# Mixture-of-experts gates spread over the partitions by DRAM round trip and broadcast DMA instead of selector matmuls

A Trainium2 kernel in raw Bass, reviewed for correctness before it was run.

## The reference

~~~python
import numpy as np
import jax
import jax.numpy as jnp
def _softmax(x, axis=-1):
    return jax.nn.softmax(x, axis=axis)
def _gelu(x):
    return jax.nn.gelu(x, approximate=True)
def _silu(x):
    return jax.nn.silu(x)
def _sigmoid(x):
    return jax.nn.sigmoid(x)
def _layernorm(x, axis=-1, eps=1e-05):
    m = jnp.mean(x, axis=axis, keepdims=True)
    v = jnp.var(x, axis=axis, keepdims=True)
    return (x - m) / jnp.sqrt(v + eps)
def _scatter_add(tgt, idx, src, axis=0):
    return tgt.at[idx].add(src)
def _segment_sum(src, seg, n):
    return jax.ops.segment_sum(src, seg, n)
kernel_name = 'mk_seq_postln_d1_jaxref_r8_f0b7d1'
def setup_inputs(seed: int=0):
    np.random.seed(seed)
    _w = jnp.asarray
    def _L0_attn_setup():
        import jax, jax.numpy as jnp
        import numpy as np
        def _sin_rpe(Lq, d_model, dtype):
            inv_freq = 1.0 / 10000.0 ** (jnp.arange(0, d_model, 2, dtype=jnp.float32) / d_model)
            pos = jnp.arange(-(Lq - 1), Lq, dtype=jnp.float32)
            ang = pos[:, None] * inv_freq[None, :]
            emb = jnp.zeros((2 * Lq - 1, d_model), dtype=jnp.float32)
            emb = emb.at[:, 0::2].set(jnp.sin(ang)).at[:, 1::2].set(jnp.cos(ang))
            return emb.astype(dtype)
        def _rel_shift(x):
            B, H, Lq, Lr = x.shape
            xp = jnp.concatenate([jnp.zeros((B, H, Lq, 1), x.dtype), x], axis=-1)
            xp = xp.reshape(B, H, Lr + 1, Lq)
            return xp[:, :, 1:].reshape(B, H, Lq, Lr)[..., Lr - Lq:]
        key = jax.random.key(seed)
        ks = jax.random.split(key, 7)
        B, Lq, D, H = (1, 256, 128, 16)
        d_head = D // H
        s = 0.02
        return {'w': jax.random.normal(ks[0], (B, Lq, D), jnp.float32), 'Wq': jax.random.normal(ks[1], (D, D), jnp.float32) * s, 'Wk': jax.random.normal(ks[2], (D, D), jnp.float32) * s, 'Wv': jax.random.normal(ks[3], (D, D), jnp.float32) * s, 'Wr': jax.random.normal(ks[4], (D, D), jnp.float32) * s, 'u_bias': jax.random.normal(ks[5], (H, d_head), jnp.float32) * 0.02, 'v_bias': jax.random.normal(ks[6], (H, d_head), jnp.float32) * 0.02}
    _L0_attn_in = _L0_attn_setup()
    def _L0_ffn_setup():
        import jax, jax.numpy as jnp
        import numpy as np
        key = jax.random.key(seed)
        ks = jax.random.split(key, 7)
        B, N, D, F, E = (4, 256, 128, 512, 8)
        s_in = 1.0 / np.sqrt(D)
        s_ff = 1.0 / np.sqrt(F)
        return {'x': jax.random.normal(ks[0], (B, N, D), dtype=jnp.float32), 'Wg': jax.random.normal(ks[1], (D, E), dtype=jnp.float32) * s_in, 'bg': jnp.zeros((E,), dtype=jnp.float32), 'W1': jax.random.normal(ks[2], (E, D, F), dtype=jnp.float32) * s_in, 'b1': jnp.zeros((E, F), dtype=jnp.float32), 'W2': jax.random.normal(ks[3], (E, F, D), dtype=jnp.float32) * s_ff, 'b2': jnp.zeros((E, D), dtype=jnp.float32)}
    _L0_ffn_in = _L0_ffn_setup()
    _d = {'L0_attn_w': _L0_attn_in['w'], 'L0_attn_Wq': _L0_attn_in['Wq'], 'L0_attn_Wk': _L0_attn_in['Wk'], 'L0_attn_Wv': _L0_attn_in['Wv'], 'L0_attn_Wr': _L0_attn_in['Wr'], 'L0_attn_u_bias': _L0_attn_in['u_bias'], 'L0_attn_v_bias': _L0_attn_in['v_bias'], 'L0_ffn_Wg': _L0_ffn_in['Wg'], 'L0_ffn_bg': _L0_ffn_in['bg'], 'L0_ffn_W1': _L0_ffn_in['W1'], 'L0_ffn_b1': _L0_ffn_in['b1'], 'L0_ffn_W2': _L0_ffn_in['W2'], 'L0_ffn_b2': _L0_ffn_in['b2']}
    _x0 = _d['L0_attn_w']
    _d['L0_attn_w'] = jax.random.normal(jax.random.fold_in(jax.random.key(seed), 1), (16, 256, 128), dtype=_x0.dtype)
    del _x0
    return _d
def reference(L0_attn_w, L0_attn_Wq, L0_attn_Wk, L0_attn_Wv, L0_attn_Wr, L0_attn_u_bias, L0_attn_v_bias, L0_ffn_Wg, L0_ffn_bg, L0_ffn_W1, L0_ffn_b1, L0_ffn_W2, L0_ffn_b2):
    def _L0_attn_ref(w, Wq, Wk, Wv, Wr, u_bias, v_bias):
        import jax, jax.numpy as jnp
        import numpy as np
        def _sin_rpe(Lq, d_model, dtype):
            inv_freq = 1.0 / 10000.0 ** (jnp.arange(0, d_model, 2, dtype=jnp.float32) / d_model)
            pos = jnp.arange(-(Lq - 1), Lq, dtype=jnp.float32)
            ang = pos[:, None] * inv_freq[None, :]
            emb = jnp.zeros((2 * Lq - 1, d_model), dtype=jnp.float32)
            emb = emb.at[:, 0::2].set(jnp.sin(ang)).at[:, 1::2].set(jnp.cos(ang))
            return emb.astype(dtype)
        def _rel_shift(x):
            B, H, Lq, Lr = x.shape
            xp = jnp.concatenate([jnp.zeros((B, H, Lq, 1), x.dtype), x], axis=-1)
            xp = xp.reshape(B, H, Lr + 1, Lq)
            return xp[:, :, 1:].reshape(B, H, Lq, Lr)[..., Lr - Lq:]
        B, Lq, D = w.shape
        H, d_head = u_bias.shape
        scale = 1.0 / np.sqrt(d_head).astype(np.float32)
        r = _sin_rpe(Lq, D, w.dtype)
        q = (w @ Wq.T).reshape(B, Lq, H, d_head).transpose(0, 2, 1, 3)
        k = (w @ Wk.T).reshape(B, Lq, H, d_head).transpose(0, 2, 1, 3)
        v = (w @ Wv.T).reshape(B, Lq, H, d_head).transpose(0, 2, 1, 3)
        rp = (r @ Wr.T).reshape(2 * Lq - 1, H, d_head).transpose(1, 0, 2)
        AC = jnp.einsum('bhid,bhjd->bhij', q + u_bias[None, :, None, :], k)
        BD = jnp.einsum('bhid,hjd->bhij', q + v_bias[None, :, None, :], rp)
        BD = _rel_shift(BD)
        attn = jax.nn.softmax((AC + BD) * scale, axis=-1)
        out = jnp.einsum('bhij,bhjd->bhid', attn, v)
        return out.transpose(0, 2, 1, 3).reshape(B, Lq, D)
    def _L0_ffn_ref(x, Wg, bg, W1, b1, W2, b2):
        import jax, jax.numpy as jnp
        import numpy as np
        TOP_K = 2
        gate_scores = jax.nn.softmax(x @ Wg + bg, axis=-1)
        topk_scores, topk_idx = jax.lax.top_k(gate_scores, TOP_K)
        h = jax.nn.relu(jnp.einsum('bnd,edf->ebnf', x, W1) + b1[:, None, None, :])
        eo = jnp.einsum('ebnf,efd->ebnd', h, W2) + b2[:, None, None, :]
        eo_bne = jnp.transpose(eo, (1, 2, 0, 3))
        gathered = jnp.take_along_axis(eo_bne, topk_idx[..., None], axis=2)
        output = jnp.sum(topk_scores[..., None] * gathered, axis=2)
        return output
    x = L0_attn_w
    x = _layernorm(x + _L0_attn_ref(x, L0_attn_Wq, L0_attn_Wk, L0_attn_Wv, L0_attn_Wr, L0_attn_u_bias, L0_attn_v_bias), axis=-1)
    x = _layernorm(x + _L0_ffn_ref(x, L0_ffn_Wg, L0_ffn_bg, L0_ffn_W1, L0_ffn_b1, L0_ffn_W2, L0_ffn_b2), axis=-1)
    return x
_drawn_inputs = setup_inputs
def setup_inputs(seed=0):
    import zlib
    import numpy as np
    out = dict(_drawn_inputs(seed))
    spreads = {'L0_ffn_bg': (0.0, 0.1), 'L0_ffn_b1': (0.0, 0.275), 'L0_ffn_b2': (0.0, 0.1)}
    factors = {'L0_attn_Wq': 8.0,
     'L0_attn_Wk': 8.0,
     'L0_attn_Wr': 8.0,
     'L0_attn_u_bias': 8.0,
     'L0_attn_v_bias': 24.028}
    for name, (base, spread) in spreads.items():
        noise = np.random.default_rng([zlib.crc32(name.encode()), seed]).standard_normal(out[name].shape)
        drawn = base * np.exp(spread * noise) if base else spread * noise
        out[name] = jnp.asarray(drawn.astype(out[name].dtype))
    for name, factor in factors.items():
        out[name] = (out[name] * factor).astype(out[name].dtype)
    return out
~~~

## The kernel before

This version passed the check below.

Parts that the change does not touch are left out, as marked.

~~~python
from contextlib import ExitStack
import numpy as np
import concourse.bass as bass
from concourse import mybir
F32 = mybir.dt.float32
F32R = mybir.dt.float32r
ALU = mybir.AluOpType
ACT = mybir.ActivationFunctionType
AX = mybir.AxisListType
P = 128
B, L, D = 16, 256, 128
H = 16
DH = D // H
E, F = 8, 512
FC = F // P
TOK = B * L
SCALE = 1.0 / float(np.sqrt(np.float32(DH)))
EPS = 1e-5
NHI = 8
HALF = 2
LO = 16
SHIFT = HALF * LO
NREL = L + SHIFT
REL_PAD = 2 * L
GB = 2
GS = 2 * GB
NG = B // GB
STEP_TILES = 4
UNIT_STEPS = LO // STEP_TILES
PAIR = 2
PAIRS = H // PAIR
PAIR_UNITS = PAIR * HALF
PAIR_STEPS = PAIR_UNITS * UNIT_STEPS
STEPS = PAIRS * PAIR_STEPS
VG = 4
VQ = B // VG
VE = DH + 1
VW = 32
PV_LAG = UNIT_STEPS + 1
OUT_LAG = PV_LAG + UNIT_STEPS
TAIL = PV_LAG + 1
POOL_LOADS = 9
TILES = TOK // P
CHUNK = 512
CHUNKS = TOK // CHUNK
CT = CHUNK // P
HN = E * FC
def attention_moe_kernel(nc, w_tok, wT, WqT, WkT, WvT, WrT, u_bias, v_bias, sin_low, sin_up, ident_in, order_in,
                         sel_in, Wg, bg, W1, b1T, W2, b2, out):
    with ExitStack() as whole:
        def sem(name):
            return whole.enter_context(nc.semaphore(name))
        def alloc(stack, name, shape, dt=F32):
            return stack.enter_context(nc.sbuf_tensor(name, shape, dt))
        def psum(stack, name, shape):
            return stack.enter_context(nc.psum_tensor(name, shape, F32))
        q_rel_dram = nc.dram_tensor("q_rel_dram", [D, HALF, NHI, 2, B, 2, LO], F32).ap()
        q_key_dram = nc.dram_tensor("q_key_dram", [D, HALF, B, NHI, 2, LO], F32).ap()
        key_dram = nc.dram_tensor("key_dram", [D, B, 2 * L], F32).ap()
        rel_table = nc.dram_tensor("rel_dram", [D, 2, 2, REL_PAD], F32)
        rel_dram = rel_table.ap()
        rel_windows = bass.AP(rel_table, 0, [[DH * 4 * REL_PAD, H], [SHIFT, NHI], [REL_PAD, DH * 4], [1, NREL]])
        attn = alloc(whole, "attn", [P, TILES, D])
        x_sb = alloc(whole, "x_sb", [P, TILES, D])
        ident = alloc(whole, "ident", [P, P])
        att = ExitStack()
        v_all = alloc(att, "v_all", [P, TILES, H, DH + 1])
        q_rel = alloc(att, "q_rel", [P, HALF, NHI, B, 2, LO], F32R)
        q_key = alloc(att, "q_key", [P, HALF, NHI, B, 2, LO], F32R)
# ... lines 70 to 88 left out
        C_LOADS = 9
        STORES = 2
        with ExitStack() as st:
# ... lines 92 to 119 left out
            def _(sp):
# ... lines 121 to 127 left out
                sp.dma_start(sins[:, 1, :], sin_up).then_inc(c_loaded, 16)
                sp.dma_start(ident[:], ident_in).then_inc(c_loaded, 16)
                for c in range(4):
                    part = slice(c * 1024, (c + 1) * 1024)
# ... lines 132 to 157 left out
            def _(pe):
                pe.wait_ge(c_loaded, 16 * C_LOADS)
                for c in range(NG):
# ... lines 161 to 164 left out
                    if c >= 2:
                        pe.wait_ge(q_full, c - 1)
                    nc.tensor.matmul(q_ps[:, slot, :], wq_sb[:], cols, start=True, stop=True).then_inc(q_done, 1)
                    if c >= 2:
                        pe.wait_ge(k_full, c - 1)
                    nc.tensor.matmul(k_ps[:, slot, :], wk_sb[:], cols, start=True, stop=True).then_inc(k_done, 1)
                    if c >= 2:
                        pe.wait_ge(v_copied, c - 1)
# ... lines 173 to 181 left out
            def _(act):
                act.wait_ge(biases_scaled, 1)
                for c in range(NG):
# ... lines 185 to 195 left out
                    act.wait_ge(k_done, c + 1)
                    nc.scalar.copy(full_k[:, slot], k_ps[:, slot, :].rearrange("p (b i) -> p b i", b=GB)).then_inc(
                        k_full, 1)
                    act.wait_ge(q_full, c + 1)
# ... lines 200 to 203 left out
                    for half in range(HALF):
                        nc.scalar.copy(stage_q[:, slot, half, :, :, 0, :], key_view(slot, half))
                    nc.scalar.copy(stage_k[:, slot, :, 0, :], full_k[:, slot]).then_inc(high_done, 1)
                    if c == 0:
                        act.wait_ge(rel_done, 1)
                        nc.scalar.copy(rel_stage[:, :, 0, :], rel_ps[:]).then_inc(rel_high, 1)
            @block.vector
            def _(dve):
                nc.vector.memset(full_v[:, :, :, L:L + SHIFT], 0.0)
                nc.vector.memset(v_all[:, :, :, DH:DH + 1], 1.0)
                dve.wait_ge(c_loaded, 16 * C_LOADS)
                nc.vector.tensor_scalar(bias[:, 2:4], bias[:, 0:2], SCALE, None, ALU.mult).then_inc(biases_scaled, 1)
                for c in range(NG):
                    slot = c % 2
# ... lines 218 to 228 left out
                    nc.vector.tensor_tensor(stage_k[:, slot, :, 1, :], full_k[:, slot],
                                            stage_k[:, slot, :, 0, :].bitcast(F32),
                                            ALU.subtract).then_inc(low_done, 1)
                    if c == 0:
                        dve.wait_ge(rel_high, 1)
                        nc.vector.tensor_tensor(rel_stage[:, :, 1, :], rel_ps[:],
                                                rel_stage[:, :, 0, :].bitcast(F32),
                                                ALU.subtract).then_inc(rel_low, 1)
            @block.gpsimd
            def _(pool):
# ... lines 239 to 260 left out
        Q_LOADED = 16 * (NHI + B)
        HEAD_LOADED = 16 * 2
        with ExitStack() as st:
# ... lines 264 to 323 left out
            def _(pool):
# ... lines 325 to 327 left out
                def values(pair, first):
                    for hd in range(PAIR):
# ... lines 330 to 337 left out
                        nc.gpsimd.tensor_tensor(v_head[:, hd, :, VE:2 * VE], v_full[:],
                                                v_head[:, hd, :, 0:VE].bitcast(F32),
                                                ALU.subtract).then_inc(v_ready, 1)
                values(0, True)
                with pool.Fori(1, PAIRS) as pair:
                    values(pair, False)
            @block.tensor
            def _(pe):
# ... lines 346 to 374 left out
                def turn_out(pair, k, at):
# ... lines 376 to 380 left out
                    nc.tensor.transpose(ot_ps[:, q * VG:(q + 1) * VG, :].rearrange("p g x -> p (g x)"), o_sb[:],
                                        ident[:]).then_inc(o_turned, 1)
                def values(pair, k, at):
                    v = k - PV_LAG
# ... lines 385 to 421 left out
            def _(dve):
                def low_parts(pair, k, c):
                    v = k - 1
                    dve.wait_ge(turned_high, pair * (2 * PAIR_STEPS) + (2 * v + c + 1))
                    high, low = turned_views(v // UNIT_STEPS, v, c)
                    nc.vector.tensor_tensor(low, t_ps[:, c], high.bitcast(F32), ALU.subtract).then_inc(turned_low, 1)
                def step(pair, k, at):
                    if at < STEPS:
                        dve.wait_ge(scores_done, pair * PAIR_STEPS + (k + 1))
                        nc.vector.tensor_reduce(neg_max[:, k % 2, :], s_ps[:, k % 2], axis=AX.X, op=ALU.max,
                                                negate=True).then_inc(max_done, 1)
                    if 1 <= at <= STEPS:
                        for c in range(2):
# ... lines 435 to 445 left out
                    if out:
                        dve.wait_ge(o_turned, pair * PAIR_STEPS + (n + 1) * UNIT_STEPS)
                        nc.vector.tensor_copy(low_sums[:], ot_ps[:, :, VE:2 * VE]).then_inc(low_moved, 1)
                        dve.wait_ge(low_moved, pair * PAIR_UNITS + (n + 1))
                        nc.vector.tensor_tensor(sums[:], ot_ps[:, :, 0:VE], low_sums[:], ALU.add).then_inc(summed, 1)
                        dve.wait_ge(summed, pair * PAIR_UNITS + (n + 1))
                        nc.vector.reciprocal(recip[:], sums[:, :, DH]).then_inc(recip_done, 1)
# ... lines 453 to 455 left out
                        nc.vector.tensor_tensor(dst, sums[:, :, 0:DH], recip[:].unsqueeze(2).to_broadcast([P, B, DH]),
                                                ALU.mult).then_inc(o_scaled, 1)
                each_step(dve, step)
            @block.scalar
            def _(act):
                def step(pair, k, at):
                    if 1 <= at <= STEPS:
                        v = k - 1
                        unit = v // UNIT_STEPS
                        for c in range(2):
# ... lines 466 to 468 left out
                            high, low = turned_views(unit, v, c)
                            nc.scalar.copy(high, t_ps[:, c]).then_inc(turned_high, 1)
                    if at < STEPS:
                        act.wait_ge(max_done, pair * PAIR_STEPS + (k + 1))
# ... lines 473 to 490 left out
        w1_high = sem("w1_high")
        w2_loaded = sem("w2_loaded")
        w2_high = sem("w2_high")
        logits_done = sem("logits_done")
        shifted = sem("shifted")
        exp_gates = sem("exp_gates")
        gates_split = sem("gates_split")
        g_turned = sem("g_turned")
        g_copied = sem("g_copied")
        MORE = 6
        ffn = ExitStack()
        w2h = alloc(ffn, "w2h", [P, E, FC, D], F32R)
        w2l = alloc(ffn, "w2l", [P, E, FC, D], F32R)
        w1h = alloc(ffn, "w1h", [P, E, F], F32R)
        w1l = alloc(ffn, "w1l", [P, E, F], F32R)
        b1_sb = alloc(ffn, "b1_sb", [P, HN])
        xh = alloc(ffn, "xh", [P, TOK], F32R)
        xl = alloc(ffn, "xl", [P, TOK], F32R)
        gT = alloc(ffn, "gT", [2 * E, TOK], F32R)
        sel = alloc(ffn, "sel", [2 * E, E, P], F32R)
        b2_sb = alloc(ffn, "b2_sb", [2 * E, D])
        with ExitStack() as st:
            w1_sb = alloc(st, "w1_sb", [P, E, F])
            w2_sb = alloc(st, "w2_sb", [P, E, FC, D])
            sel_raw = alloc(st, "sel_raw", [2 * E, E, P])
            wg_sb = alloc(st, "wg_sb", [P, E])
            bg_sb = alloc(st, "bg_sb", [P, E])
            order = alloc(st, "order", [P, E])
            stats = alloc(st, "stats", [P, TILES, 6])
            mv = alloc(st, "mv", [P, TILES, 2])
            var = alloc(st, "var", [P, TILES])
            root = alloc(st, "root", [P, TILES])
            rstd = alloc(st, "rstd", [P, TILES])
            xfull = alloc(st, "xfull", [P, 2, CT, P])
            logit = alloc(st, "logit", [P, TILES, E])
            gate = alloc(st, "gate", [P, TILES, E])
            red = alloc(st, "red", [P, TILES])
            rest = alloc(st, "rest", [P, TILES, E])
            keep = alloc(st, "keep", [P, TILES, E])
            picked = alloc(st, "picked", [P, 2, TILES, E])
            place = alloc(st, "place", [P, TILES, E])
            gate_split = alloc(st, "gate_split", [P, TILES, E, 2])
            xt_ps = psum(st, "xt_ps", [P, 4, CT, P])
            l_ps = psum(st, "l_ps", [P, 512])
            g_ps = psum(st, "g_ps", [2 * E, 2, CHUNK])
            block = st.enter_context(nc.Block())
            @block.sync
            def _(sp):
                sp.wait_ge(x_loaded, 16)
                sp.dma_start(wg_sb[:], Wg).then_inc(more_loaded, 16)
                sp.dma_start(bg_sb[:], bg.partition_broadcast(P)).then_inc(more_loaded, 16)
                sp.dma_start(order[:], order_in).then_inc(more_loaded, 16)
                sp.dma_start(sel_raw[:], sel_in).then_inc(more_loaded, 16)
                sp.dma_start(b1_sb[:], b1T).then_inc(more_loaded, 16)
                sp.dma_start(b2_sb[:], b2).then_inc(more_loaded, 16)
                sp.dma_start(w1_sb[:], W1.rearrange("e d f -> d e f")).then_inc(w1_loaded, 16)
                sp.dma_start(w2_sb[:], W2.rearrange("e (c p) d -> p e c d", p=P)).then_inc(w2_loaded, 16)
            @block.gpsimd
            def _(pool):
                pool.wait_ge(w1_loaded, 16)
                nc.gpsimd.tensor_copy(w1h[:], w1_sb[:]).then_inc(w1_high, 1)
                pool.wait_ge(w1_high, 1)
                nc.gpsimd.tensor_tensor(w1l[:], w1_sb[:], w1h[:].bitcast(F32), ALU.subtract)
                pool.wait_ge(w2_loaded, 16)
                nc.gpsimd.tensor_copy(w2h[:], w2_sb[:]).then_inc(w2_high, 1)
                pool.wait_ge(w2_high, 1)
                nc.gpsimd.tensor_tensor(w2l[:], w2_sb[:], w2h[:].bitcast(F32), ALU.subtract)
            @block.vector
            def _(dve):
                links = [0]
                def link(ins):
                    links[0] += 1
                    ins.then_inc(chain, 1)
                    dve.wait_ge(chain, links[0])
                def spread(row):
                    return row.unsqueeze(2).to_broadcast([P, TILES, E])
                def moments(c):
# ... lines 568 to 574 left out
                    link(last)
                    nc.vector.tensor_scalar(var[:, tiles], mv[:, tiles, 1], EPS, None, ALU.add).then_inc(var_ready, 1)
                def normalise(c):
                    tiles = slice(c * CT, (c + 1) * CT)
# ... lines 579 to 584 left out
                def low_part(c):
                    dve.wait_ge(x_high, c + 1)
                    dve.wait_ge(x_copied, c + 1)
                    cols = slice(c * CHUNK, (c + 1) * CHUNK)
                    nc.vector.tensor_tensor(xl[:, cols], xfull[:, c % 2].rearrange("p a b -> p (a b)"),
                                            xh[:, cols].bitcast(F32), ALU.subtract).then_inc(x_low, 1)
                dve.wait_ge(x_loaded, 16)
                for c in range(CHUNKS + 2):
                    if c < CHUNKS:
                        moments(c)
                    if 1 <= c <= CHUNKS:
                        normalise(c - 1)
                    if c >= 2:
                        low_part(c - 2)
                dve.wait_ge(more_loaded, 16 * MORE)
                nc.vector.tensor_copy(sel[:], sel_raw[:])
                dve.wait_ge(logits_done, CHUNKS)
                link(nc.vector.tensor_tensor(logit[:], l_ps[:, 0:TILES * E].rearrange("p (t e) -> p t e", e=E),
                                             bg_sb[:].unsqueeze(1).to_broadcast([P, TILES, E]), ALU.add))
                link(nc.vector.tensor_reduce(red[:], logit[:], axis=AX.X, op=ALU.max))
                nc.vector.tensor_tensor(logit[:], logit[:], spread(red[:]), ALU.subtract).then_inc(shifted, 1)
                dve.wait_ge(exp_gates, 1)
                link(nc.vector.tensor_reduce(red[:], gate[:], axis=AX.X, op=ALU.add))
                link(nc.vector.reciprocal(red[:], red[:]))
                link(nc.vector.tensor_tensor(gate[:], gate[:], spread(red[:]), ALU.mult))
                for n in range(2):
                    source = rest if n else gate
                    link(nc.vector.tensor_reduce(red[:], source[:], axis=AX.X, op=ALU.max))
                    link(nc.vector.tensor_tensor(place[:], source[:], spread(red[:]), ALU.is_equal))
                    link(nc.vector.scalar_tensor_tensor(place[:], place[:], -float(E),
                                                        order[:].unsqueeze(1).to_broadcast([P, TILES, E]),
                                                        ALU.mult, ALU.add))
                    link(nc.vector.tensor_reduce(red[:], place[:], axis=AX.X, op=ALU.min))
                    link(nc.vector.tensor_tensor(picked[:, n], place[:], spread(red[:]), ALU.is_equal))
                    if n == 0:
                        link(nc.vector.scalar_tensor_tensor(rest[:], picked[:, 0], -2.0, gate[:], ALU.mult, ALU.add))
                link(nc.vector.tensor_tensor(keep[:], picked[:, 0], picked[:, 1], ALU.add))
                link(nc.vector.tensor_tensor(gate[:], gate[:], keep[:], ALU.mult))
                link(nc.vector.tensor_copy(gate_split[:, :, :, 0].bitcast(F32R), gate[:]))
                nc.vector.tensor_tensor(gate_split[:, :, :, 1], gate[:], gate_split[:, :, :, 0],
                                        ALU.subtract).then_inc(gates_split, 1)
            @block.scalar
            def _(act):
                def take_root(c):
                    act.wait_ge(var_ready, c + 1)
                    tiles = slice(c * CT, (c + 1) * CT)
                    nc.scalar.activation(root[:, tiles], var[:, tiles], ACT.Sqrt).then_inc(root_done, 1)
                for c in range(2):
                    take_root(c)
                for c in range(CHUNKS):
                    if c + 2 < CHUNKS:
                        take_root(c + 2)
                    act.wait_ge(x_turned, c + 1)
# ... lines 638 to 640 left out
                    nc.scalar.copy(xh[:, c * CHUNK:(c + 1) * CHUNK],
                                   xt_ps[:, c % 4].rearrange("p a b -> p (a b)")).then_inc(x_high, 1)
                    nc.scalar.copy(xfull[:, c % 2], xt_ps[:, c % 4]).then_inc(x_copied, 1)
                act.wait_ge(shifted, 1)
                nc.scalar.activation(gate[:], logit[:], ACT.Exp).then_inc(exp_gates, 1)
                for c in range(CHUNKS):
                    act.wait_ge(g_turned, c + 1)
                    nc.scalar.copy(gT[:, c * CHUNK:(c + 1) * CHUNK], g_ps[:, c % 2, :]).then_inc(g_copied, 1)
            @block.tensor
            def _(pe):
                def logits(c):
                    pe.wait_ge(x_copied, c + 1)
                    for t in range(CT):
                        n = c * CT + t
                        last = nc.tensor.matmul(l_ps[:, n * E:(n + 1) * E], xfull[:, c % 2, t, :], wg_sb[:],
                                                start=True, stop=True)
                    last.then_inc(logits_done, 1)
                pe.wait_ge(more_loaded, 16 * MORE)
                for c in range(CHUNKS):
                    pe.wait_ge(normed, c + 1)
                    if c >= 4:
                        pe.wait_ge(x_high, c - 3)
                        pe.wait_ge(x_copied, c - 3)
                    for t in range(CT):
                        last = nc.tensor.transpose(xt_ps[:, c % 4, t, :], x_sb[:, CT * c + t, :], ident[:])
                    last.then_inc(x_turned, 1)
                    if c:
                        logits(c - 1)
                logits(CHUNKS - 1)
                pe.wait_ge(gates_split, 1)
                for c in range(CHUNKS):
                    if c >= 2:
                        pe.wait_ge(g_copied, c - 1)
                    for t in range(CT):
                        last = nc.tensor.transpose(g_ps[:, c % 2, t * P:(t + 1) * P],
                                                   gate_split[:, CT * c + t].rearrange("p e l -> p (e l)"), ident[:])
                    last.then_inc(g_turned, 1)
        h_done = sem("h_done")
        h_gated = sem("h_gated")
        h_relu_done = sem("h_relu_done")
        h_low_done = sem("h_low_done")
        h_used = sem("h_used")
        gate_spread = sem("gate_spread")
        gate_read = sem("gate_read")
        y_copied = sem("y_copied")
        y_turned = sem("y_turned")
        y_read = sem("y_read")
        chain4 = sem("chain4")
        var4 = sem("var4")
        root4 = sem("root4")
        out_ready = sem("out_ready")
        out_stored = [sem(f"out_stored{i}") for i in range(2)]
        LAGH = 3
        COPY_AT = 4
        TURN_AT = 8
        NORM_AT = 12
        ROOT_AT = 16
        SCALE_AT = 20
        LINKS = 3
        with ExitStack() as st:
            h_sb = alloc(st, "h_sb", [P, 4, CHUNK])
            h_full = alloc(st, "h_full", [P, 2, CHUNK])
            h_high = alloc(st, "h_high", [P, 4, CHUNK], F32R)
            h_low = alloc(st, "h_low", [P, 4, CHUNK], F32R)
            gate_sb = alloc(st, "gate_sb", [P, 2, CHUNK])
            y_sb = alloc(st, "y_sb", [P, CHUNK])
            z_sb = alloc(st, "z_sb", [P, CT, D])
            out_sb = alloc(st, "out_sb", [P, 2, CT, D])
            stats4 = alloc(st, "stats4", [P, CT, 6])
            mv4 = alloc(st, "mv4", [P, CT, 2])
            var_sb = alloc(st, "var_sb", [P, CT])
            root_sb = alloc(st, "root_sb", [P, CT])
            rstd_sb = alloc(st, "rstd_sb", [P, CT])
            pause = alloc(st, "pause", [P, 1])
            h_ps = psum(st, "h_ps", [P, 4, CHUNK])
            y_ps = psum(st, "y_ps", [P, 2, CHUNK])
            spread_ps = psum(st, "spread_ps", [P, CHUNK])
            yt_ps = psum(st, "yt_ps", [P, CT, P])
            block = st.enter_context(nc.Block())
            def each_chunk(eng, chunk):
                for s in range(2):
                    chunk(0, s, s > 0, True)
                with eng.Fori(1, CHUNKS // 2) as pair:
                    for s in range(2):
                        chunk(pair, s, True, True)
                chunk(CHUNKS // 2, 0, True, False)
            @block.tensor
            def _(pe):
                def chunk(pair, s, before, now):
                    c = pair * 2 + s
                    cols = bass.ds(c * CHUNK, CHUNK)
                    for n in range(HN):
                        if now:
                            e = n // FC
                            spread = 0 if n == 0 else e + 1 if n % FC == 1 and e < E - 1 else None
                            part = slice((n % FC) * P, (n % FC + 1) * P)
                            if before or n >= 4:
                                pe.wait_ge(h_gated, c * HN + (n - 3))
                            if spread is not None and (before or spread):
                                pe.wait_ge(gate_read, c * E + spread)
                            if n == LAGH and (not isinstance(c, int) or c >= 2):
                                pe.wait_ge(y_copied, c - 1)
                            o = h_ps[:, n % 4, :]
                            nc.tensor.matmul(o, w1h[:, e, part], xh[:, cols], start=True, stop=False)
                            nc.tensor.matmul(o, w1h[:, e, part], xl[:, cols], start=False, stop=False)
                            nc.tensor.matmul(o, w1l[:, e, part], xh[:, cols], start=False,
                                             stop=True).then_inc(h_done, 1)
                            if spread is not None:
                                nc.tensor.matmul(spread_ps[:], sel[:, spread, :], gT[:, cols], start=True,
                                                 stop=True).then_inc(gate_spread, 1)
                        if n >= LAGH and now or n < LAGH and before:
                            m = (n - LAGH) % HN
                            slot = s if n >= LAGH else 1 - s
                            o = y_ps[:, slot, :]
                            if m == 0:
                                nc.tensor.matmul(o, b2_sb[:], gT[:, cols].bitcast(F32), start=True, stop=False)
                            pe.wait_ge(h_low_done, c * HN + (n - LAGH + 1))
                            w2_high, w2_low = [w[:, m // FC, m % FC, :] for w in (w2h, w2l)]
                            nc.tensor.matmul(o, w2_high, h_high[:, m % 4, :], start=False, stop=False)
                            nc.tensor.matmul(o, w2_low, h_high[:, m % 4, :], start=False, stop=False)
                            nc.tensor.matmul(o, w2_high, h_low[:, m % 4, :], start=False,
                                             stop=m == HN - 1).then_inc(h_used, 1)
                        if n == TURN_AT and before:
                            pe.wait_ge(y_copied, c)
                            if not isinstance(c, int) or c > 1:
                                pe.wait_ge(y_read, c - 1)
                            for t in range(CT):
                                last = nc.tensor.transpose(yt_ps[:, t, :], y_sb[:, t * P:(t + 1) * P], ident[:])
                            last.then_inc(y_turned, 1)
                each_chunk(pe, chunk)
            @block.scalar
            def _(act):
                def read_gates(c, e):
                    act.wait_ge(gate_spread, c * E + (e + 1))
                    if not isinstance(c, int) or c * E + e >= 2:
                        act.wait_ge(h_gated, c * HN + FC * (e - 1))
                    nc.scalar.copy(gate_sb[:, e % 2, :], spread_ps[:]).then_inc(gate_read, 1)
                def chunk(pair, s, before, now):
                    c = pair * 2 + s
                    if now:
                        read_gates(c, 0)
                    for n in range(HN):
                        if now:
                            act.wait_ge(h_gated, c * HN + (n + 1))
                            if before or n >= 4:
                                act.wait_ge(h_used, c * HN + (n - 3))
                            nc.scalar.activation(h_high[:, n % 4, :], h_sb[:, n % 4, :], ACT.Relu)
                            if before or n >= 2:
                                act.wait_ge(h_low_done, c * HN + (n - 1))
                            nc.scalar.activation(h_full[:, n % 2, :], h_sb[:, n % 4, :], ACT.Relu).then_inc(
                                h_relu_done, 1)
                            if n % FC == 1 and n // FC < E - 1:
                                read_gates(c, n // FC + 1)
                        if n == COPY_AT and before:
                            act.wait_ge(h_used, c * HN)
                            if not isinstance(c, int) or c > 1:
                                act.wait_ge(y_turned, c - 1)
                            nc.scalar.copy(y_sb[:], y_ps[:, 1 - s, :]).then_inc(y_copied, 1)
                        if n == ROOT_AT and before:
                            act.wait_ge(var4, c)
                            nc.scalar.activation(root_sb[:], var_sb[:], ACT.Sqrt).then_inc(root4, 1)
                each_chunk(act, chunk)
            @block.vector
            def _(dve):
                def finish(c, s):
                    link = (c - 1) * LINKS
                    dve.wait_ge(y_turned, c)
                    nc.vector.tensor_tensor(z_sb[:], yt_ps[:], x_sb[:, bass.ds((c - 1) * CT, CT), :],
                                            ALU.add).then_inc(y_read, 1)
                    dve.wait_ge(y_read, c)
                    for t in range(CT):
                        last = nc.vector.bn_stats(stats4[:, t, :], z_sb[:, t, :])
                    last.then_inc(chain4, 1)
                    dve.wait_ge(chain4, link + 1)
                    nc.vector.memset(pause[:], 0.0)
                    for t in range(CT):
                        last = nc.vector.bn_aggr(mv4[:, t, :], stats4[:, t, :])
                    last.then_inc(chain4, 1)
                    dve.wait_ge(chain4, link + 2)
                    nc.vector.tensor_scalar(var_sb[:], mv4[:, :, 1], EPS, None, ALU.add).then_inc(var4, 1)
                def scale(pair, c, s):
                    link = (c - 1) * LINKS
                    dve.wait_ge(root4, c)
                    nc.vector.reciprocal(rstd_sb[:], root_sb[:]).then_inc(chain4, 1)
                    dve.wait_ge(chain4, link + 3)
                    if not isinstance(c, int) or c > 2:
                        dve.wait_ge(out_stored[0], pair * 16)
                    for t in range(CT):
                        last = nc.vector.tensor_scalar(out_sb[:, 1 - s, t, :], z_sb[:, t, :], mv4[:, t, 0:1],
                                                       rstd_sb[:, t:t + 1], ALU.subtract, ALU.mult)
                    last.then_inc(out_ready, 1)
                def chunk(pair, s, before, now):
                    c = pair * 2 + s
                    for n in range(HN):
                        if now:
                            dve.wait_ge(h_done, c * HN + (n + 1))
                            if n % FC == 0:
                                dve.wait_ge(gate_read, c * E + (n // FC + 1))
                            if before or n >= 4:
                                dve.wait_ge(h_relu_done, c * HN + (n - 3))
                            nc.vector.scalar_tensor_tensor(h_sb[:, n % 4, :], h_ps[:, n % 4, :], b1_sb[:, n:n + 1],
                                                           gate_sb[:, (n // FC) % 2, :], ALU.add,
                                                           ALU.mult).then_inc(h_gated, 1)
                        if n == NORM_AT and before:
                            finish(c, s)
                        if n == SCALE_AT and before:
                            scale(pair, c, s)
                each_chunk(dve, chunk)
            @block.gpsimd
            def _(pool):
                def chunk(pair, s, before, now):
                    c = pair * 2 + s
                    if not now:
                        return
                    for n in range(HN):
                        pool.wait_ge(h_relu_done, c * HN + (n + 1))
                        if before or n >= 4:
                            pool.wait_ge(h_used, c * HN + (n - 3))
                        nc.gpsimd.tensor_tensor(h_low[:, n % 4, :], h_full[:, n % 2, :],
                                                h_high[:, n % 4, :].bitcast(F32), ALU.subtract).then_inc(h_low_done, 1)
                each_chunk(pool, chunk)
            @block.sync
            def _(sp):
                for c in range(CHUNKS):
                    if c:
                        sp.wait_ge(out_stored[(c - 1) % 2], 16 * ((c + 1) // 2))
                    sp.wait_ge(out_ready, c + 1)
                    sp.dma_start(out[c * CT:(c + 1) * CT].rearrange("t p d -> p t d"),
                                 out_sb[:, c % 2]).then_inc(out_stored[c % 2], 16)
                for s in range(2):
                    sp.wait_ge(out_stored[s], 16 * (CHUNKS // 2))
        ffn.close()
def sinusoids():
    inv = np.float32(1.0) / np.float32(10000.0) ** (np.arange(0, D, 2, dtype=np.float32) / np.float32(D))
    ang = np.arange(-(L - 1), L, dtype=np.float32)[:, None] * inv[None, :].astype(np.float32)
    emb = np.zeros((2 * L - 1, D), np.float32)
    emb[:, 0::2] = np.sin(ang)
    emb[:, 1::2] = np.cos(ang)
    low = np.zeros((D, REL_PAD), np.float32)
    up = np.zeros((D, REL_PAD), np.float32)
    low[:, 0:L] = emb.T[:, L - 1:2 * L - 1]
    up[:, L + 1:2 * L - 1] = emb.T[:, 0:L - 2]
    return low, up
def kernel(L0_attn_w, L0_attn_Wq, L0_attn_Wk, L0_attn_Wv, L0_attn_Wr, L0_attn_u_bias, L0_attn_v_bias, L0_ffn_Wg,
           L0_ffn_bg, L0_ffn_W1, L0_ffn_b1, L0_ffn_W2, L0_ffn_b2):
    import concourse.bacc as bacc
    from concourse.bass_utils import run_bass_kernel_spmd
    w = np.asarray(L0_attn_w)
    low, up = sinusoids()
    sel = np.zeros((2 * E, E, P), np.float32)
    for e in range(E):
        sel[2 * e:2 * e + 2, e, :] = 1.0
    arrays = {
        "w_tok": w.reshape(B, NHI, HALF, LO, D).transpose(0, 2, 1, 3, 4).reshape(TILES, P, D),
        "wT": w.reshape(TOK, D).T,
        "WqT": np.asarray(L0_attn_Wq).T,
        "WkT": np.asarray(L0_attn_Wk).T,
        "WvT": np.asarray(L0_attn_Wv).T,
        "WrT": np.asarray(L0_attn_Wr).T,
        "u_bias": np.asarray(L0_attn_u_bias).reshape(D, 1),
        "v_bias": np.asarray(L0_attn_v_bias).reshape(D, 1),
        "sin_low": low,
        "sin_up": up,
        "ident_in": np.eye(P, dtype=np.float32),
        "order_in": np.tile(np.arange(E, 2 * E, dtype=np.float32), (P, 1)),
        "sel_in": sel,
        "Wg": np.asarray(L0_ffn_Wg),
        "bg": np.asarray(L0_ffn_bg),
        "W1": np.asarray(L0_ffn_W1),
        "b1T": np.asarray(L0_ffn_b1).reshape(HN, P).T,
        "W2": np.asarray(L0_ffn_W2),
        "b2": np.repeat(np.asarray(L0_ffn_b2), 2, axis=0),
    }
    arrays = {f"{n}_dram": np.ascontiguousarray(a) for n, a in arrays.items()}
    nc = bacc.Bacc("TRN2", target_bir_lowering=False, num_devices=1)
    args = [nc.dram_tensor(n, a.shape, F32, kind="ExternalInput").ap() for n, a in arrays.items()]
    out = nc.dram_tensor("out_dram", (TILES, P, D), F32, kind="ExternalOutput").ap()
    attention_moe_kernel(nc, *args, out)
# ... lines 919 to 922 left out
~~~

## The change

The expert phase needs each token's gate value on all 128 partitions. The new version transposes the fp32 gates into `gT`, stores them once to `gate_dram`, and lets the sync queue broadcast half a chunk of gates (four experts by 512 tokens) at a time into the space of `attn`, which is no longer needed. This takes the selector matmuls off TensorE and the PSUM copies off ScalarE. It also frees a PSUM bank and removes the high/low split of the gates, so they stay exact fp32.

~~~diff
--- before.py
+++ after.py
@@ -45,9 +45,9 @@
 CHUNKS = TOK // CHUNK
 CT = CHUNK // P
 HN = E * FC
 def attention_moe_kernel(nc, w_tok, wT, WqT, WkT, WvT, WrT, u_bias, v_bias, sin_low, sin_up, ident_in, order_in,
-                         sel_in, Wg, bg, W1, b1T, W2, b2, out):
+                         Wg, bg, W1, b1T, W2, b2, out):
     with ExitStack() as whole:
         def sem(name):
             return whole.enter_context(nc.semaphore(name))
         def alloc(stack, name, shape, dt=F32):
@@ -59,8 +59,9 @@
         key_dram = nc.dram_tensor("key_dram", [D, B, 2 * L], F32).ap()
         rel_table = nc.dram_tensor("rel_dram", [D, 2, 2, REL_PAD], F32)
         rel_dram = rel_table.ap()
         rel_windows = bass.AP(rel_table, 0, [[DH * 4 * REL_PAD, H], [SHIFT, NHI], [REL_PAD, DH * 4], [1, NREL]])
+        gate_dram = nc.dram_tensor("gate_dram", [E, TOK], F32).ap()
         attn = alloc(whole, "attn", [P, TILES, D])
         x_sb = alloc(whole, "x_sb", [P, TILES, D])
         ident = alloc(whole, "ident", [P, P])
         att = ExitStack()
@@ -493,27 +494,26 @@
         w2_high = sem("w2_high")
         logits_done = sem("logits_done")
         shifted = sem("shifted")
         exp_gates = sem("exp_gates")
-        gates_split = sem("gates_split")
+        gates_done = sem("gates_done")
         g_turned = sem("g_turned")
         g_copied = sem("g_copied")
-        MORE = 6
+        g_stored = sem("g_stored")
+        MORE = 5
         ffn = ExitStack()
         w2h = alloc(ffn, "w2h", [P, E, FC, D], F32R)
         w2l = alloc(ffn, "w2l", [P, E, FC, D], F32R)
         w1h = alloc(ffn, "w1h", [P, E, F], F32R)
         w1l = alloc(ffn, "w1l", [P, E, F], F32R)
         b1_sb = alloc(ffn, "b1_sb", [P, HN])
         xh = alloc(ffn, "xh", [P, TOK], F32R)
         xl = alloc(ffn, "xl", [P, TOK], F32R)
-        gT = alloc(ffn, "gT", [2 * E, TOK], F32R)
-        sel = alloc(ffn, "sel", [2 * E, E, P], F32R)
-        b2_sb = alloc(ffn, "b2_sb", [2 * E, D])
+        gT = alloc(ffn, "gT", [E, TOK])
+        b2_sb = alloc(ffn, "b2_sb", [E, D])
         with ExitStack() as st:
             w1_sb = alloc(st, "w1_sb", [P, E, F])
             w2_sb = alloc(st, "w2_sb", [P, E, FC, D])
-            sel_raw = alloc(st, "sel_raw", [2 * E, E, P])
             wg_sb = alloc(st, "wg_sb", [P, E])
             bg_sb = alloc(st, "bg_sb", [P, E])
             order = alloc(st, "order", [P, E])
             stats = alloc(st, "stats", [P, TILES, 6])
@@ -528,24 +528,24 @@
             rest = alloc(st, "rest", [P, TILES, E])
             keep = alloc(st, "keep", [P, TILES, E])
             picked = alloc(st, "picked", [P, 2, TILES, E])
             place = alloc(st, "place", [P, TILES, E])
-            gate_split = alloc(st, "gate_split", [P, TILES, E, 2])
             xt_ps = psum(st, "xt_ps", [P, 4, CT, P])
             l_ps = psum(st, "l_ps", [P, 512])
-            g_ps = psum(st, "g_ps", [2 * E, 2, CHUNK])
+            g_ps = psum(st, "g_ps", [E, 2, CHUNK])
             block = st.enter_context(nc.Block())
             @block.sync
             def _(sp):
                 sp.wait_ge(x_loaded, 16)
                 sp.dma_start(wg_sb[:], Wg).then_inc(more_loaded, 16)
                 sp.dma_start(bg_sb[:], bg.partition_broadcast(P)).then_inc(more_loaded, 16)
                 sp.dma_start(order[:], order_in).then_inc(more_loaded, 16)
-                sp.dma_start(sel_raw[:], sel_in).then_inc(more_loaded, 16)
                 sp.dma_start(b1_sb[:], b1T).then_inc(more_loaded, 16)
                 sp.dma_start(b2_sb[:], b2).then_inc(more_loaded, 16)
                 sp.dma_start(w1_sb[:], W1.rearrange("e d f -> d e f")).then_inc(w1_loaded, 16)
                 sp.dma_start(w2_sb[:], W2.rearrange("e (c p) d -> p e c d", p=P)).then_inc(w2_loaded, 16)
+                sp.wait_ge(g_copied, CHUNKS)
+                sp.dma_start(gate_dram, gT[:]).then_inc(g_stored, 16)
             @block.gpsimd
             def _(pool):
                 pool.wait_ge(w1_loaded, 16)
                 nc.gpsimd.tensor_copy(w1h[:], w1_sb[:]).then_inc(w1_high, 1)
@@ -596,9 +596,8 @@
                         normalise(c - 1)
                     if c >= 2:
                         low_part(c - 2)
                 dve.wait_ge(more_loaded, 16 * MORE)
-                nc.vector.tensor_copy(sel[:], sel_raw[:])
                 dve.wait_ge(logits_done, CHUNKS)
                 link(nc.vector.tensor_tensor(logit[:], l_ps[:, 0:TILES * E].rearrange("p (t e) -> p t e", e=E),
                                              bg_sb[:].unsqueeze(1).to_broadcast([P, TILES, E]), ALU.add))
                 link(nc.vector.tensor_reduce(red[:], logit[:], axis=AX.X, op=ALU.max))
@@ -618,12 +617,9 @@
                     link(nc.vector.tensor_tensor(picked[:, n], place[:], spread(red[:]), ALU.is_equal))
                     if n == 0:
                         link(nc.vector.scalar_tensor_tensor(rest[:], picked[:, 0], -2.0, gate[:], ALU.mult, ALU.add))
                 link(nc.vector.tensor_tensor(keep[:], picked[:, 0], picked[:, 1], ALU.add))
-                link(nc.vector.tensor_tensor(gate[:], gate[:], keep[:], ALU.mult))
-                link(nc.vector.tensor_copy(gate_split[:, :, :, 0].bitcast(F32R), gate[:]))
-                nc.vector.tensor_tensor(gate_split[:, :, :, 1], gate[:], gate_split[:, :, :, 0],
-                                        ALU.subtract).then_inc(gates_split, 1)
+                nc.vector.tensor_tensor(gate[:], gate[:], keep[:], ALU.mult).then_inc(gates_done, 1)
             @block.scalar
             def _(act):
                 def take_root(c):
                     act.wait_ge(var_ready, c + 1)
@@ -666,23 +662,22 @@
                     last.then_inc(x_turned, 1)
                     if c:
                         logits(c - 1)
                 logits(CHUNKS - 1)
-                pe.wait_ge(gates_split, 1)
+                pe.wait_ge(gates_done, 1)
                 for c in range(CHUNKS):
                     if c >= 2:
                         pe.wait_ge(g_copied, c - 1)
                     for t in range(CT):
                         last = nc.tensor.transpose(g_ps[:, c % 2, t * P:(t + 1) * P],
-                                                   gate_split[:, CT * c + t].rearrange("p e l -> p (e l)"), ident[:])
+                                                   gate[:, CT * c + t, :], ident[:])
                     last.then_inc(g_turned, 1)
         h_done = sem("h_done")
         h_gated = sem("h_gated")
         h_relu_done = sem("h_relu_done")
         h_low_done = sem("h_low_done")
         h_used = sem("h_used")
-        gate_spread = sem("gate_spread")
-        gate_read = sem("gate_read")
+        gates_spread = [sem(f"gates_spread{i}") for i in range(2)]
         y_copied = sem("y_copied")
         y_turned = sem("y_turned")
         y_read = sem("y_read")
         chain4 = sem("chain4")
@@ -701,9 +696,10 @@
             h_sb = alloc(st, "h_sb", [P, 4, CHUNK])
             h_full = alloc(st, "h_full", [P, 2, CHUNK])
             h_high = alloc(st, "h_high", [P, 4, CHUNK], F32R)
             h_low = alloc(st, "h_low", [P, 4, CHUNK], F32R)
-            gate_sb = alloc(st, "gate_sb", [P, 2, CHUNK])
+            HE = E // 2
+            gate_sb = attn[:].rearrange("p (u e a) d -> p u e (a d)", u=2, e=HE)
             y_sb = alloc(st, "y_sb", [P, CHUNK])
             z_sb = alloc(st, "z_sb", [P, CT, D])
             out_sb = alloc(st, "out_sb", [P, 2, CT, D])
             stats4 = alloc(st, "stats4", [P, CT, 6])
@@ -713,9 +709,8 @@
             rstd_sb = alloc(st, "rstd_sb", [P, CT])
             pause = alloc(st, "pause", [P, 1])
             h_ps = psum(st, "h_ps", [P, 4, CHUNK])
             y_ps = psum(st, "y_ps", [P, 2, CHUNK])
-            spread_ps = psum(st, "spread_ps", [P, CHUNK])
             yt_ps = psum(st, "yt_ps", [P, CT, P])
             block = st.enter_context(nc.Block())
             def each_chunk(eng, chunk):
                 for s in range(2):
@@ -731,30 +726,24 @@
                     cols = bass.ds(c * CHUNK, CHUNK)
                     for n in range(HN):
                         if now:
                             e = n // FC
-                            spread = 0 if n == 0 else e + 1 if n % FC == 1 and e < E - 1 else None
                             part = slice((n % FC) * P, (n % FC + 1) * P)
                             if before or n >= 4:
                                 pe.wait_ge(h_gated, c * HN + (n - 3))
-                            if spread is not None and (before or spread):
-                                pe.wait_ge(gate_read, c * E + spread)
                             if n == LAGH and (not isinstance(c, int) or c >= 2):
                                 pe.wait_ge(y_copied, c - 1)
                             o = h_ps[:, n % 4, :]
                             nc.tensor.matmul(o, w1h[:, e, part], xh[:, cols], start=True, stop=False)
                             nc.tensor.matmul(o, w1h[:, e, part], xl[:, cols], start=False, stop=False)
                             nc.tensor.matmul(o, w1l[:, e, part], xh[:, cols], start=False,
                                              stop=True).then_inc(h_done, 1)
-                            if spread is not None:
-                                nc.tensor.matmul(spread_ps[:], sel[:, spread, :], gT[:, cols], start=True,
-                                                 stop=True).then_inc(gate_spread, 1)
                         if n >= LAGH and now or n < LAGH and before:
                             m = (n - LAGH) % HN
                             slot = s if n >= LAGH else 1 - s
                             o = y_ps[:, slot, :]
                             if m == 0:
-                                nc.tensor.matmul(o, b2_sb[:], gT[:, cols].bitcast(F32), start=True, stop=False)
+                                nc.tensor.matmul(o, b2_sb[:], gT[:, cols], start=True, stop=False)
                             pe.wait_ge(h_low_done, c * HN + (n - LAGH + 1))
                             w2_high, w2_low = [w[:, m // FC, m % FC, :] for w in (w2h, w2l)]
                             nc.tensor.matmul(o, w2_high, h_high[:, m % 4, :], start=False, stop=False)
                             nc.tensor.matmul(o, w2_low, h_high[:, m % 4, :], start=False, stop=False)
@@ -769,17 +758,10 @@
                             last.then_inc(y_turned, 1)
                 each_chunk(pe, chunk)
             @block.scalar
             def _(act):
-                def read_gates(c, e):
-                    act.wait_ge(gate_spread, c * E + (e + 1))
-                    if not isinstance(c, int) or c * E + e >= 2:
-                        act.wait_ge(h_gated, c * HN + FC * (e - 1))
-                    nc.scalar.copy(gate_sb[:, e % 2, :], spread_ps[:]).then_inc(gate_read, 1)
                 def chunk(pair, s, before, now):
                     c = pair * 2 + s
-                    if now:
-                        read_gates(c, 0)
                     for n in range(HN):
                         if now:
                             act.wait_ge(h_gated, c * HN + (n + 1))
                             if before or n >= 4:
@@ -788,10 +770,8 @@
                             if before or n >= 2:
                                 act.wait_ge(h_low_done, c * HN + (n - 1))
                             nc.scalar.activation(h_full[:, n % 2, :], h_sb[:, n % 4, :], ACT.Relu).then_inc(
                                 h_relu_done, 1)
-                            if n % FC == 1 and n // FC < E - 1:
-                                read_gates(c, n // FC + 1)
                         if n == COPY_AT and before:
                             act.wait_ge(h_used, c * HN)
                             if not isinstance(c, int) or c > 1:
                                 act.wait_ge(y_turned, c - 1)
@@ -833,14 +813,14 @@
                     c = pair * 2 + s
                     for n in range(HN):
                         if now:
                             dve.wait_ge(h_done, c * HN + (n + 1))
-                            if n % FC == 0:
-                                dve.wait_ge(gate_read, c * E + (n // FC + 1))
+                            if n % (HE * FC) == 0:
+                                dve.wait_ge(gates_spread[n // (HE * FC)], c * 16 + 16)
                             if before or n >= 4:
                                 dve.wait_ge(h_relu_done, c * HN + (n - 3))
                             nc.vector.scalar_tensor_tensor(h_sb[:, n % 4, :], h_ps[:, n % 4, :], b1_sb[:, n:n + 1],
-                                                           gate_sb[:, (n // FC) % 2, :], ALU.add,
+                                                           gate_sb[:, n // (HE * FC), (n // FC) % HE, :], ALU.add,
                                                            ALU.mult).then_inc(h_gated, 1)
                         if n == NORM_AT and before:
                             finish(c, s)
                         if n == SCALE_AT and before:
@@ -860,14 +840,27 @@
                                                 h_high[:, n % 4, :].bitcast(F32), ALU.subtract).then_inc(h_low_done, 1)
                 each_chunk(pool, chunk)
             @block.sync
             def _(sp):
-                for c in range(CHUNKS):
+                def spread_gates(c, half):
                     if c:
-                        sp.wait_ge(out_stored[(c - 1) % 2], 16 * ((c + 1) // 2))
-                    sp.wait_ge(out_ready, c + 1)
-                    sp.dma_start(out[c * CT:(c + 1) * CT].rearrange("t p d -> p t d"),
-                                 out_sb[:, c % 2]).then_inc(out_stored[c % 2], 16)
+                        sp.wait_ge(h_gated, (c - 1) * HN + (half + 1) * HE * FC)
+                    cols = gate_dram[half * HE:(half + 1) * HE, c * CHUNK:(c + 1) * CHUNK]
+                    sp.dma_start(gate_sb[:, half], cols.partition_broadcast(P)).then_inc(gates_spread[half], 16)
+                sp.wait_ge(g_stored, 16)
+                for half in range(2):
+                    spread_gates(0, half)
+                for c in range(CHUNKS + 1):
+                    if c < CHUNKS - 1:
+                        spread_gates(c + 1, 0)
+                    if c:
+                        if c > 1:
+                            sp.wait_ge(out_stored[c % 2], 16 * (c // 2))
+                        sp.wait_ge(out_ready, c)
+                        sp.dma_start(out[(c - 1) * CT:c * CT].rearrange("t p d -> p t d"),
+                                     out_sb[:, (c - 1) % 2]).then_inc(out_stored[(c - 1) % 2], 16)
+                    if c < CHUNKS - 1:
+                        spread_gates(c + 1, 1)
                 for s in range(2):
                     sp.wait_ge(out_stored[s], 16 * (CHUNKS // 2))
         ffn.close()
 def sinusoids():
@@ -886,11 +879,8 @@
     import concourse.bacc as bacc
     from concourse.bass_utils import run_bass_kernel_spmd
     w = np.asarray(L0_attn_w)
     low, up = sinusoids()
-    sel = np.zeros((2 * E, E, P), np.float32)
-    for e in range(E):
-        sel[2 * e:2 * e + 2, e, :] = 1.0
     arrays = {
         "w_tok": w.reshape(B, NHI, HALF, LO, D).transpose(0, 2, 1, 3, 4).reshape(TILES, P, D),
         "wT": w.reshape(TOK, D).T,
         "WqT": np.asarray(L0_attn_Wq).T,
@@ -902,15 +892,14 @@
         "sin_low": low,
         "sin_up": up,
         "ident_in": np.eye(P, dtype=np.float32),
         "order_in": np.tile(np.arange(E, 2 * E, dtype=np.float32), (P, 1)),
-        "sel_in": sel,
         "Wg": np.asarray(L0_ffn_Wg),
         "bg": np.asarray(L0_ffn_bg),
         "W1": np.asarray(L0_ffn_W1),
         "b1T": np.asarray(L0_ffn_b1).reshape(HN, P).T,
         "W2": np.asarray(L0_ffn_W2),
-        "b2": np.repeat(np.asarray(L0_ffn_b2), 2, axis=0),
+        "b2": np.asarray(L0_ffn_b2),
     }
     arrays = {f"{n}_dram": np.ascontiguousarray(a) for n, a in arrays.items()}
     nc = bacc.Bacc("TRN2", target_bir_lowering=False, num_devices=1)
     args = [nc.dram_tensor(n, a.shape, F32, kind="ExternalInput").ap() for n, a in arrays.items()]
~~~

## The check

The check is the build for the chip, then a run in the instruction-level simulator with its race detector on. The run must end, and the outputs must be finite and agree with the reference within bounds. The ways it can end:

A. it passes
B. a data race: two accesses to the same memory (SBUF, PSUM or DRAM) that nothing orders, a PSUM bank conflict among them
C. a semaphore race: a wait that different increments can meet, or an increment or clear that is not ordered with a wait and can change what the wait sees
D. deadlock or hang: instructions wait on each other for ever, whether the build finds the cycle, the simulator stops, or the run times out
E. NaN or inf turns up in an output or on the way
F. wrong values: finite, but they differ from the reference by more than the check allows
G. a read of memory that was never written or still holds another tile's data, or an access out of bounds
H. the build refuses the kernel: no space, an operand or instruction that the hardware rules do not allow, or a check of the builder such as low-precision accumulation
I. the chip stops the program with an error

## The review, before the run

**Gate store.** ScalarE writes `gT` and raises `g_copied` once per chunk. The store follows `sp.wait_ge(g_copied, CHUNKS)`. The next block begins with `sp.wait_ge(g_stored, 16)` before any broadcast reads `gate_dram`. Both sides have shape [8, 4096]. Safe.

**`attn` reused as `gate_sb`.** The view `"p (u e a) d -> p u e (a d)"` with u=2, e=4 leaves a=4, so each expert gets 4·128 = 512 contiguous floats. `attn` is allocated in `whole`. In the shown code of the last block the residual comes from `x_sb`, not `attn`. Any read in the gating block is separated by the block boundary, which the passing version already needed: `w1l` is written with no increment and read by TensorE in the next block.

**Broadcast shape.** The source [4, 512] becomes [128, 4, 512], equal to `gate_sb[:, half]`. DVE reads `[n // 16, (n // 4) % 4]`, which is expert n//4. Columns follow the token order of `xh`. Safe if `partition_broadcast` prepends a dimension for a 2-D source as it does for `bg`.

**Overwriting gates still in use.** Broadcast (c, half) waits for `h_gated` ≥ (c−1)·32 + (half+1)·16.
- For half 0 this is the end of n=0..15 of chunk c−1; for half 1, the end of n=16..31.
- The increment sits on the reading instruction itself, so the reads are complete.

**`gates_spread` counts.** Each half has its own semaphore, and DVE waits for `c * 16 + 16`. Broadcast c+1 is issued only after DVE has consumed chunk c, which required broadcast c to be complete. No two DMAs on one semaphore are in flight together. The highest value is 128.

**Order on the sync queue (deadlock).** This place deserves the least trust, since one in-order program now serves loads and stores.
- Iteration c issues spread(c+1, 0) at `h_gated` ≥ 32c+16, stores chunk c−1 at `out_ready` ≥ c, then issues spread(c+1, 1) at 32c+32.
- `out_ready` = c comes from `scale` in chunk c at n=20. That needs spread(c, 1), issued at the end of iteration c−1.
- `scale` also waits for `out_stored[0]` ≥ 16·pair. The newest store it can need is chunk c−2, issued in iteration c−1.
- Nothing in iteration c waits on chunk c+1. The last spreads (chunk 7) are issued at c=6; iterations 7 and 8 only store.

**Stores and `out_sb`.** For even chunks DVE waits on `out_stored[0]` although it writes slot 1. This is sound if stores are serial. With d=c−1, the new wait `out_stored[c % 2]` ≥ 16·(c//2) equals the old `out_stored[(d-1)%2]` ≥ 16·((d+1)//2), so store d still waits for d−1. The final waits are 64 each, matching four stores per slot.

**Removed waits.** Without `gate_read`, these other hazards keep explicit waits:
- `h_ps` by `h_gated`
- `h_sb` by `h_relu_done`
- `h_high` by `h_used`
- `h_full` by `h_low_done`
- `y_ps` by `y_copied`
- `yt_ps` by `y_read`

**Gating block.** `MORE = 5` matches wg, bg, order, b1 and b2. `gates_done` sits on the last write of `gate`. The transpose takes [128, 8] to [8, 128] in fp32, and the two slots of `g_ps` remain guarded by `g_copied`.

**PSUM and SBUF.** The last block uses 4+2+1 = 7 banks. SBUF use shrinks.

**Numerics.** The bias matmul is fp32 with K=8 and an unrepeated `b2`, consistent with unsplit gates. Expert gates are now exact. The argument order of the kernel and of `arrays` agree after `sel_in` is removed.

Chances: A 92%, B 2%, C 1%, D 1%, E 0.5%, F 1%, G 0.5%, H 1.5%, I 0.5%.

Forecast: A

## The result

The version passed the check.

## Why

The pass agrees with the orderings readable in the changed lines. No run with a line altered is shown, so each slip below is reasoned from the code and not run.

**Gates to DRAM and back.** The store of `gT` follows `sp.wait_ge(g_copied, CHUNKS)`, so all eight ScalarE copies are done. The broadcasts follow `sp.wait_ge(g_stored, 16)`. Without that second wait, nothing shown orders completion of the DRAM write before the reads. The Trainium skill's page "DMA: Bandwidth & Descriptors" says that sharing a queue does not order two DMAs.

**Refilling a half of `gate_sb`.** The guard is `sp.wait_ge(h_gated, (c - 1) * HN + (half + 1) * HE * FC)`. With `HN` = 32 and `HE * FC` = 16, half 0 of chunk 1 waits for 16 and half 1 for 32. Each increment sits on the `scalar_tensor_tensor` that reads the gates, so 16 means the sixteen reads of half 0 have ended. With `half` in place of `half + 1`, the broadcast into half 0 could overwrite gates that DVE still had to read.

**Two semaphores for two halves.** The first two broadcasts are issued back to back, so both can be in flight. Each half has its own entry in `gates_spread`, and DVE waits for `c * 16 + 16`. A refill is issued only after DVE has used the previous fill, so one semaphore never counts two broadcasts in flight. One shared semaphore would let partial increments of both satisfy a wait for 16.

**One queue for loads and stores.** In iteration c, SP issues `spread_gates(c + 1, 0)`, then waits with `sp.wait_ge(out_ready, c)` and stores chunk c−1, then issues `spread_gates(c + 1, 1)`. DVE raises `out_ready` to c at n=20 of chunk c. To get there it needs half 1 of chunk c at n=16, and SP issued that in iteration c−1, or before the loop for chunk 0. The cycle therefore stays open.

Had iteration c kept the old target `c + 1`, SP would stand at that wait, with the broadcast of half 1 for chunk c+1 behind it. DVE would stand at n=16 of chunk c+1, before the `scale` that raises `out_ready`. SP would wait for DVE and DVE for SP.

**`out_sb` slots.** From c=2 on (inside `Fori` c is no Python int, so the test holds), the one store semaphore that `scale` waits on is `out_stored[0]`, even when it writes slot 1. That is enough because stores are serial: `sp.wait_ge(out_stored[c % 2], 16 * (c // 2))` holds each store until the one before has finished. For c=4, the value 32 means stores 0 and 2 are done, and store 2 was issued only after store 1, the last reader of slot 1, had finished.

**Layout and numbers.** The view of `attn` gives each expert 4·128 = 512 floats, in the order in which `cols` delivers them. The gates are no longer split, and the contraction with `gT` has 8 rows, so `b2` must no longer be repeated; both were changed together.

**Not settled.** A single verdict does not test each guard separately. The earlier use of `attn` lies partly in left-out lines, and its separation from the broadcasts rests on the block boundary. The pass says nothing about speed.

## On a chip

The pass leaves open the time that sixteen broadcasts of 1 MiB each take beside the stores, and whether DVE waits for them; no profile is shown. It also leaves open how closely the simulator's `F32R` rounding matches the chip, which nothing shown settles. The DRAM round trip itself rests on full-count semaphore waits, which the Trainium skill's page "DMA: Bandwidth & Descriptors" gives as the sign that the data has landed.

## The review in hindsight

The forecast of A was right. The deciding step was the walk along the sync queue: "Nothing in iteration c waits on chunk c+1", backed by following `out_ready` to n=20 of chunk c and half 1 of that chunk to iteration c−1. That was the place where the change put broadcasts, with their waits, in front of the store waits on one in-order queue.

The rewrite of `out_stored[(d-1)%2]` into `out_stored[c % 2]` was also checked by substitution, and it closed the hidden dependence of slot 1 on serial stores.

One point stayed conditional: "Safe if `partition_broadcast` prepends a dimension for a 2-D source as it does for `bg`". The printed part of the kernel before shows only the one-dimensional use. The build and the correct output now support the reading. The list of remaining hazards names a semaphore for each buffer without quoting the waits, which is thin, but those waits are unchanged from the passing version.

## What to carry to other kernels

When loads and stores are merged onto one in-order queue, write out one iteration and trace each wait back to the instruction that raises it; every load on this queue that the instruction needs must stand ahead of the wait. When a buffer is refilled by DMA with no drain or block boundary between, check that the guard counts increments placed on the reading instructions, on a later compute instruction of the same engine, or on an instruction issued after a wait for one of these, and that its threshold covers the last read. Give each buffer slot with a DMA in flight its own semaphore, unless the wait takes the total of all the DMAs on it; and wait for the full count before a dependent DMA through DRAM, as the Trainium skill's page "DMA: Bandwidth & Descriptors" requires.
